# Moving the u/v projection bias from a VectorE add into the PSUM accumulation on TensorE, with a new bias operand prepared during setup

A Trainium2 kernel in raw Bass, reviewed for correctness before it was run.

## The reference

~~~python
import numpy as np
import jax
import jax.numpy as jnp
def _softmax(x, axis=-1):
    return jax.nn.softmax(x, axis=axis)
def _gelu(x):
    return jax.nn.gelu(x, approximate=True)
def _silu(x):
    return jax.nn.silu(x)
def _sigmoid(x):
    return jax.nn.sigmoid(x)
def _layernorm(x, axis=-1, eps=1e-05):
    m = jnp.mean(x, axis=axis, keepdims=True)
    v = jnp.var(x, axis=axis, keepdims=True)
    return (x - m) / jnp.sqrt(v + eps)
def _scatter_add(tgt, idx, src, axis=0):
    return tgt.at[idx].add(src)
def _segment_sum(src, seg, n):
    return jax.ops.segment_sum(src, seg, n)
kernel_name = 'mk_vit_tower_cls_d1_tok_img1024_r4_911b40'
def setup_inputs(seed: int=0):
    np.random.seed(seed)
    _w = jnp.asarray
    def _rec_inputs():
        import jax
        import jax.numpy as jnp
        _rk = jax.random.key(seed)
        x = jax.random.uniform(jax.random.fold_in(_rk, 1), (32, 3, 256, 256), jnp.float32, 0.0, 1)
        cls_tok = 0.02 * jax.random.normal(jax.random.fold_in(_rk, 5), (1, 1, 256), jnp.float32)
        return (x, cls_tok)
    x, cls_tok = _rec_inputs()
    def _L0_tok_setup():
        import jax, jax.numpy as jnp
        import numpy as np
        _GRAY_W = (0.2989, 0.587, 0.114)
        key = jax.random.key(seed)
        x = jax.random.uniform(key, (32, 3, 256, 256), dtype=jnp.float32)
        sx = jnp.array([[-3.0, 0.0, 3.0], [-10.0, 0.0, 10.0], [-3.0, 0.0, 3.0]], dtype=jnp.float32)
        scharr = jnp.stack([sx, sx.T])[:, None, :, :]
        return {'x': x, 'scharr': scharr}
    _L0_tok_all = _L0_tok_setup()
    _L0_tok_in = {k: v for k, v in _L0_tok_all.items() if k in ('scharr',)}
    del _L0_tok_all
    def _L0_attn_setup():
        import jax, jax.numpy as jnp
        import numpy as np
        D_MODEL = 256
        NUM_HEADS = 16
        HEAD_DIM = D_MODEL // NUM_HEADS
        LN_EPS = 1e-05
        def _layernorm(x, gamma, beta):
            mu = jnp.mean(x, axis=-1, keepdims=True)
            var = jnp.mean(jnp.square(x - mu), axis=-1, keepdims=True)
            return (x - mu) * jax.lax.rsqrt(var + LN_EPS) * gamma + beta
        key = jax.random.key(seed)
        ks = jax.random.split(key, 7)
        B, S, D = (2, 512, D_MODEL)
        x = jax.random.normal(ks[0], (B, S, D), dtype=jnp.float32)
        lim1 = 1.0 / np.sqrt(D)
        W1 = jax.random.uniform(ks[1], (D, 4 * D), minval=-lim1, maxval=lim1, dtype=jnp.float32)
        b1 = jax.random.uniform(ks[2], (4 * D,), minval=-lim1, maxval=lim1, dtype=jnp.float32)
        W2 = jax.random.uniform(ks[3], (D, D), minval=-lim1, maxval=lim1, dtype=jnp.float32)
        b2 = jax.random.uniform(ks[4], (D,), minval=-lim1, maxval=lim1, dtype=jnp.float32)
        gamma = jnp.ones((D,), dtype=jnp.float32)
        beta = jnp.zeros((D,), dtype=jnp.float32)
        return {'x': x, 'W1': W1, 'b1': b1, 'W2': W2, 'b2': b2, 'gamma': gamma, 'beta': beta}
    _L0_attn_all = _L0_attn_setup()
    _L0_attn_in = {k: v for k, v in _L0_attn_all.items() if k in ('W1', 'b1', 'W2', 'b2', 'gamma', 'beta')}
    del _L0_attn_all
    def _L0_ffn_setup():
        import jax, jax.numpy as jnp
        import numpy as np
        E, G, TOPK = (32, 16, 2)
        HID, INTER, A_INTER = (256, 512, 128)
        CAP_FACTOR = 1.25
        SCALE = 0.05
        def _stats(x):
            mean = x.mean(-1, keepdims=True)
            std = jnp.std(x, axis=-1, keepdims=True, ddof=1)
            mn = x.min(-1, keepdims=True)
            mx = x.max(-1, keepdims=True)
            l2 = jnp.linalg.norm(x, axis=-1, keepdims=True)
            sp = (jnp.abs(x) < 1e-06).astype(x.dtype).mean(-1, keepdims=True)
            return jnp.concatenate([mean, std, mn, mx, l2, sp], -1)
        key = jax.random.key(seed)
        ks = jax.random.split(key, 8)
        B, N = (4, 256)
        s = lambda k, shape, sc: jax.random.normal(k, shape, jnp.float32) * sc
        return {'x': jax.random.normal(ks[0], (B, N, HID), jnp.float32), 'r1_w': s(ks[1], (HID // 2, HID + 6), 0.02), 'r1_b': jnp.zeros((HID // 2,), jnp.float32), 'r2_w': s(ks[2], (E, HID // 2), 0.02), 'w_up': s(ks[3], (E, 2 * INTER, HID), 0.02), 'w_down': s(ks[4], (E, HID, INTER), 0.02), 'a_up': s(ks[5], (G, 2 * A_INTER, HID), 0.02), 'a_down': s(ks[6], (G, HID, A_INTER), 0.02)}
    _L0_ffn_all = _L0_ffn_setup()
    _L0_ffn_in = {k: v for k, v in _L0_ffn_all.items() if k in ('r1_w', 'r1_b', 'r2_w', 'w_up', 'w_down', 'a_up', 'a_down')}
    del _L0_ffn_all
    return {'x': x, 'cls_tok': cls_tok, 'L0_tok_scharr': _L0_tok_in['scharr'], 'L0_attn_W1': _L0_attn_in['W1'], 'L0_attn_b1': _L0_attn_in['b1'], 'L0_attn_W2': _L0_attn_in['W2'], 'L0_attn_b2': _L0_attn_in['b2'], 'L0_attn_gamma': _L0_attn_in['gamma'], 'L0_attn_beta': _L0_attn_in['beta'], 'L0_ffn_r1_w': _L0_ffn_in['r1_w'], 'L0_ffn_r1_b': _L0_ffn_in['r1_b'], 'L0_ffn_r2_w': _L0_ffn_in['r2_w'], 'L0_ffn_w_up': _L0_ffn_in['w_up'], 'L0_ffn_w_down': _L0_ffn_in['w_down'], 'L0_ffn_a_up': _L0_ffn_in['a_up'], 'L0_ffn_a_down': _L0_ffn_in['a_down']}
def reference(x, cls_tok, L0_tok_scharr, L0_attn_W1, L0_attn_b1, L0_attn_W2, L0_attn_b2, L0_attn_gamma, L0_attn_beta, L0_ffn_r1_w, L0_ffn_r1_b, L0_ffn_r2_w, L0_ffn_w_up, L0_ffn_w_down, L0_ffn_a_up, L0_ffn_a_down):
    import jax
    import jax.numpy as jnp
    def _L0_tok_ref(x, scharr):
        import jax, jax.numpy as jnp
        import numpy as np
        _GRAY_W = (0.2989, 0.587, 0.114)
        w = jnp.asarray(_GRAY_W, dtype=x.dtype)
        gray = jnp.einsum('bchw,c->bhw', x, w)[:, None]
        edges = jax.lax.conv_general_dilated(gray, scharr, window_strides=(1, 1), padding='SAME', dimension_numbers=('NCHW', 'OIHW', 'NCHW'))
        abs_edges = jnp.sqrt(jnp.square(edges))
        edge = abs_edges.sum(axis=1) / 2
        return edge
    def _L0_attn_ref(x, W1, b1, W2, b2, gamma, beta):
        import jax, jax.numpy as jnp
        import numpy as np
        D_MODEL = 256
        NUM_HEADS = 16
        HEAD_DIM = D_MODEL // NUM_HEADS
        LN_EPS = 1e-05
        def _layernorm(x, gamma, beta):
            mu = jnp.mean(x, axis=-1, keepdims=True)
            var = jnp.mean(jnp.square(x - mu), axis=-1, keepdims=True)
            return (x - mu) * jax.lax.rsqrt(var + LN_EPS) * gamma + beta
        B, S, D = x.shape
        H, Dh = (NUM_HEADS, HEAD_DIM)
        x_proj = jax.nn.silu(x @ W1 + b1)
        u, v, q, k = jnp.split(x_proj, 4, axis=-1)
        qh = q.reshape(B, S, H, Dh)
        kh = k.reshape(B, S, H, Dh)
        vh = v.reshape(B, S, H, Dh)
        scores = jnp.einsum('bqhd,bkhd->bhqk', qh, kh)
        attn = jax.nn.silu(scores) / S
        av = jnp.einsum('bhqk,bkhd->bqhd', attn, vh).reshape(B, S, D)
        y = _layernorm(av * u, gamma, beta) @ W2 + b2
        return y
    def _L0_ffn_ref(x, r1_w, r1_b, r2_w, w_up, w_down, a_up, a_down):
        import jax, jax.numpy as jnp
        import numpy as np
        E, G, TOPK = (32, 16, 2)
        HID, INTER, A_INTER = (256, 512, 128)
        CAP_FACTOR = 1.25
        SCALE = 0.05
        def _stats(x):
            mean = x.mean(-1, keepdims=True)
            std = jnp.std(x, axis=-1, keepdims=True, ddof=1)
            mn = x.min(-1, keepdims=True)
            mx = x.max(-1, keepdims=True)
            l2 = jnp.linalg.norm(x, axis=-1, keepdims=True)
            sp = (jnp.abs(x) < 1e-06).astype(x.dtype).mean(-1, keepdims=True)
            return jnp.concatenate([mean, std, mn, mx, l2, sp], -1)
        B, N, C = x.shape
        xf = x.reshape(-1, C)
        T = xf.shape[0]
        cap = int(CAP_FACTOR * T / E)
        ri = jnp.concatenate([xf, _stats(xf)], -1)
        h = jax.nn.gelu(ri @ r1_w.T + r1_b, approximate=False)
        probs = jax.nn.softmax(h @ r2_w.T, -1)
        topp, topi = jax.lax.top_k(probs, TOPK)
        wnorm = topp / topp.sum(-1, keepdims=True)
        eids = jnp.arange(E)
        hit = topi[..., None] == eids
        routed = hit.any(1)
        Wc = jnp.where(hit, wnorm[..., None], 0.0).sum(1)
        score = jnp.where(routed, probs, -jnp.inf)
        idx = jnp.argsort(-score, axis=0)[:cap].T
        valid = jnp.take_along_axis(routed.T, idx, 1)
        w = jnp.take_along_axis(Wc.T, idx, 1) * valid
        xe = xf[idx]
        up = jnp.einsum('eci,eji->ecj', xe, w_up)
        gate, upv = jnp.split(up, 2, axis=-1)
        hact = jax.nn.silu(gate) * upv
        ye = jnp.einsum('ecj,eoj->eco', hact, w_down)
        out = jnp.zeros((T, C), xf.dtype).at[idx.reshape(-1)].add((w[..., None] * ye).reshape(-1, C))
        Wmask = jnp.zeros((T, E), xf.dtype).at[idx, eids[:, None]].add(w)
        gw = SCALE * Wmask.reshape(T, G, E // G).sum(-1)
        aup = jnp.einsum('tc,gjc->tgj', xf, a_up)
        ag, av = jnp.split(aup, 2, axis=-1)
        ah = jax.nn.silu(ag) * av
        ay = jnp.einsum('tgj,goj->tgo', ah, a_down)
        out = out + jnp.einsum('tg,tgo->to', gw, ay)
        return out.reshape(B, N, C)
    h = _L0_tok_ref(x, L0_tok_scharr)
    h = jnp.concatenate([jnp.broadcast_to(cls_tok, (h.shape[0], 1, h.shape[2])), h], axis=1)
    h = h + _L0_attn_ref(_layernorm(h, axis=-1), L0_attn_W1, L0_attn_b1, L0_attn_W2, L0_attn_b2, L0_attn_gamma, L0_attn_beta)
    h = h + _L0_ffn_ref(_layernorm(h, axis=-1), L0_ffn_r1_w, L0_ffn_r1_b, L0_ffn_r2_w, L0_ffn_w_up, L0_ffn_w_down, L0_ffn_a_up, L0_ffn_a_down)
    return h
_drawn_inputs = setup_inputs
def setup_inputs(seed=0):
    import zlib
    import numpy as np
    out = dict(_drawn_inputs(seed))
    spreads = {'L0_attn_gamma': (1.0, 0.2), 'L0_attn_beta': (0.0, 0.4), 'L0_ffn_r1_b': (0.0, 0.8)}
    factors = {'cls_tok': 5.783,
     'L0_attn_b2': 4.421,
     'L0_ffn_r1_w': 8.0,
     'L0_ffn_r2_w': 8.0,
     'L0_ffn_w_up': 8.0,
     'L0_ffn_w_down': 8.0,
     'L0_ffn_a_up': 8.0,
     'L0_ffn_a_down': 8.0}
    for name, (base, spread) in spreads.items():
        noise = np.random.default_rng([zlib.crc32(name.encode()), seed]).standard_normal(out[name].shape)
        drawn = base * np.exp(spread * noise) if base else spread * noise
        out[name] = jnp.asarray(drawn.astype(out[name].dtype))
    for name, factor in factors.items():
        out[name] = (out[name] * factor).astype(out[name].dtype)
    return out
~~~

## The kernel before

This version passed the check below.

Parts that the change does not touch are left out, as marked.

~~~python
from contextlib import ExitStack
import numpy as np
import concourse.bass as bass
from concourse import mybir
P = 128
C3 = 3
D = 256
R = 256
S = R + 1
H = 16
DH = D // H
NE = 32
HID = 128
NST = 8
INTER = 512
AINTER = 128
NG = 16
SLOTS = 384
ROW = 259
LN_EPS = 1e-5
GRAY = (0.2989, 0.587, 0.114)
CAP_FACTOR = 1.25
OOB = 1 << 20
GW = 260
HB = 36
GSZ = GW * (R - 32 + HB)
GTOT = -(-2 * GSZ // P) * P
AW = R + 2
CI = 0
CSH = CI + 128
CMK = CSH + 96
CMV = CMK + 256
CBE = CMV + 512
CLE = CBE + 128
CIE = CLE + 128
CSB = CIE + 32
CTK = CSB + 1
CTJ = CTK + 4
CTM = CTJ + 8
CEM = CTM + 32
CIO = CEM + 96
CTN = CIO + 128
CP1 = CTN + 65
CBH = CP1 + 2
CRS = CBH + 128
CQM = CRS + 1
CE2 = CQM + 8
NC_ = CE2 + 2
def constants(nb):
# ... lines 50 to 80 left out
    c[:, CEM:CEM + 96] = (nb * S + S + p)[:, None] + np.tile(np.arange(3) * P, NE)[None, :]
# ... lines 82 to 88 left out
def build(nc, x, cls_rows, w1, b1uv, b1qk, w2, b2, gb, taps, r1w, r1s, r1b, r2w, wexp, consts, out,
          NB=32, CAP=321):
    f32, f32r, bf16, i32 = mybir.dt.float32, mybir.dt.float32r, mybir.dt.bfloat16, mybir.dt.int32
    ALU, ACT, AX = mybir.AluOpType, mybir.ActivationFunctionType, mybir.AxisListType
    NT = 2 * NB
    NTOK = NB * S
    JN = NB // 4
    CH = JN * S
    ctx = ExitStack()
    with ctx:
        names = set()
        def sb(name, shape, dt=f32):
            return ctx.enter_context(nc.sbuf_tensor(name, shape, dt))
        def sem(name):
            assert name not in names
            names.add(name)
            return ctx.enter_context(nc.semaphore(name))
        def dram(name, shape, dt=f32):
            return nc.dram_tensor(name, shape, dt, kind="Internal").ap()
# ... lines 108 to 110 left out
        cst = sb("cst", [P, NC_])
        ident = cst[:, CI:CI + 128]
        stats8 = sb("stats8", [P, 2, NST])
        n05 = sb("n05", [P, 6])
# ... lines 115 to 119 left out
        def s1(name, shape, dt=f32):
            return ph1.enter_context(nc.sbuf_tensor(name, shape, dt))
        w1s = s1("w1s", [P, 2, 2, 1024], f32r)
        w2s = s1("w2s", [P, 2, 2, D], f32r)
        r1ws = s1("r1ws", [P, 2, 2, HID], f32r)
        r1st = s1("r1st", [96, HID])
        band = s1("band", [3 * HB, 2, 32])
        b1uv_sb = s1("b1uv_sb", [P, 512])
        b1qk_sb = s1("b1qk_sb", [P, 4])
        bias2 = s1("bias2", [P, D])
        kc = s1("kc", [P, 2, 128])
        qc = s1("qc", [P, 2, 8])
        bk4 = s1("bk4", [P, 4])
        cls_s = s1("cls_s", [96, AW], f32r)
        clsav = s1("clsav", [P, 4, NB])
        vc = s1("vc", [96, 4, 128], f32r)
        uvc = s1("uvc", [P, 512])
        ccv = s1("ccv", [P, D])
        halo = [s1(f"halo{i}", [3 * HB, 8, R]) for i in range(2)]
        uvp = s1("uvp", [P, 2, 512])
        stt = s1("stt", [96, D])
        bn = {k: s1("bn" + k, [P, 2, 6]) for k in "azhx"}
        mv = {k: s1("mv" + k, [P, 2, 2]) for k in "azhx"}
        ve = {k: s1("ve" + k, [P, 2]) for k in "azh"}
        rs = {k: s1("rs" + k, [P, 2]) for k in "azh"}
        spare = s1("spare", [1, 1])
        sq = s1("sq", [P, 2, 2])
        ps_all = ctx.enter_context(nc.psum_tensor("ps_s", [P, 2, 2, 2, D], f32))
        ps_s = [ps_all[:, i] for i in range(2)]
        ps_av = [ctx.enter_context(nc.psum_tensor(f"ps_av{i}", [P, 512], f32)) for i in range(2)]
        ps_f = [ctx.enter_context(nc.psum_tensor(f"ps_f{i}", [P, 512], f32)) for i in range(2)]
        def wait(eng, s, value):
            if isinstance(value, int) and value <= 0:
                return
            eng.wait_ge(s, value)
        def mm3(o, lhs, rhs, first, last):
            lh, ll = lhs
            rh, rl = rhs
            nc.tensor.matmul(o, lh, rh, start=first, stop=False)
            nc.tensor.matmul(o, ll, rh, start=False, stop=False)
            return nc.tensor.matmul(o, lh, rl, start=False, stop=last)
        staging = ExitStack()
        stage = staging.enter_context(nc.sbuf_tensor("stage", [P, 6184], f32))
# ... lines 163 to 176 left out
        zeros = staging.enter_context(nc.sbuf_tensor("zeros", [P, GTOT // P], f32))
# ... lines 178 to 180 left out
        with nc.Block() as block:
# ... lines 182 to 211 left out
            def _(dve):
# ... lines 213 to 221 left out
                link(nc.vector.tensor_scalar(ve["z"][:, 0:1], mv["z"][:, 0, 1:2], LN_EPS, None, ALU.add))
                link(nc.vector.tensor_copy(w1s[:, 0, :, :], w1f))
                dve.wait_ge(su_pool, 3)
                link(nc.vector.tensor_scalar(clsn, clsf, mv["z"][:, 0, 0:1], rs["z"][:, 0:1], ALU.subtract, ALU.mult))
                for kt in range(2):
                    nc.vector.tensor_scalar(betaf[:, kt, :], ident, 0.0, gbf[:, 2 + kt:3 + kt], ALU.mult, ALU.add)
                    last = nc.vector.tensor_scalar(w2g[:, kt, :], w2f[:, kt, :], gbf[:, kt:kt + 1], None, ALU.mult)
                link(last)
                nc.vector.tensor_copy(w2s[:, 0, :, :], w2g)
                link(nc.vector.tensor_copy(r1ws[:, 0, :, :], r1f))
                nc.vector.tensor_tensor(w1s[:, 1, :, :], w1f, w1s[:, 0, :, :].bitcast(f32), ALU.subtract)
                nc.vector.tensor_tensor(w2s[:, 1, :, :], w2g, w2s[:, 0, :, :].bitcast(f32), ALU.subtract)
                for dy in range(3):
                    for f in range(2):
                        shift = cst[0:3 * HB, CSH + 32 * dy:CSH + 32 * dy + 32]
                        tap = tapf[:, f * 3 + dy:f * 3 + dy + 1]
                        if dy == 0:
                            last = nc.vector.tensor_scalar(band[:, f, :], shift, tap, None, ALU.mult)
                        else:
                            last = nc.vector.scalar_tensor_tensor(band[:, f, :], shift, tap, band[:, f, :], ALU.mult, ALU.add)
                    link(last)
                link(nc.vector.tensor_tensor(r1ws[:, 1, :, :], r1f, r1ws[:, 0, :, :].bitcast(f32), ALU.subtract))
                dve.wait_ge(su_pe, 1)
                link(nc.vector.tensor_copy(clst, ps_f[0][:, 0:256].rearrange("p (k n) -> p k n", k=2)))
                dve.wait_ge(su_pe, 3)
                nc.vector.tensor_tensor(uvp[:, 0, :], ps_f[1][:, :], b1uv_sb[:, :], ALU.add)
                link(nc.vector.tensor_tensor(bias2[:, :], ps_av[0][:, 0:256], b2f, ALU.add))
                dve.wait_ge(su_act, 1)
                for a in range(2):
                    nc.vector.tensor_scalar(kc[:, a, :], cst[:, CMK + 128 * a:CMK + 128 * a + 128], qkcf[:, 2 + a, 0:1], None, ALU.mult)
                    nc.vector.tensor_scalar(qc[:, a, :], cst[:, CQM:CQM + 8], qkcf[:, a, 0:1], None, ALU.mult)
                    nc.vector.tensor_scalar(bk4[:, 2 * a:2 * a + 2], b1qk_sb[:, 2:4], cst[:, CE2 + a:CE2 + a + 1], None, ALU.mult)
                dve.wait_ge(su_pool, 2)
                link(nc.vector.tensor_tensor(
                    vcf[0:96, :].rearrange("p (e c x) -> p e c x", e=2, c=8)[:, :, :, 0:DH],
                    cst[0:96, CMV:CMV + 512].rearrange("p (e c x) -> p e c x", e=2, c=8)[:, :, :, 0:DH],
                    uvc[0:96, 256:512].rearrange("p (c e d) -> p e c d", e=2, d=DH), ALU.mult))
                link(nc.vector.tensor_copy(vc[:, :, :].rearrange("p t c -> p (t c)"), vcf[0:96, :]))
                vrow = vc[32:64, :, :].rearrange("p t c -> p (t c)")
                nc.vector.tensor_tensor(vrow, vcf[32:64, :], vrow.bitcast(f32), ALU.subtract)
                dve.wait_ge(r1s_loaded, 16)
                nc.vector.tensor_scalar(r1st[:, :], r1st[:, :], cst[0:96, CRS:CRS + 1], None, ALU.mult)
                dve.wait_ge(su_act, 2)
                link(nc.vector.tensor_tensor(ccv[0:32, :].rearrange("p (h d) -> p h d", d=DH),
                                             uvc[0:32, 256:512].rearrange("p (h d) -> p h d", d=DH),
                                             sccf[0:32, :].unsqueeze(2).to_broadcast([32, H, DH]), ALU.mult))
            @block.tensor
            def _(pe):
                pe.wait_ge(su_dve, 5)
                for kt in range(2):
                    last = nc.tensor.transpose(ps_f[0][:, 128 * kt:128 * kt + 128], clsn[:, 128 * kt:128 * kt + 128], ident)
                last.then_inc(su_pe, 1)
                pe.wait_ge(su_dve, 12)
# ... lines 275 to 289 left out
            def _(act):
# ... lines 291 to 294 left out
                act.wait_ge(su_dve, 13)
                nc.scalar.activation(uvc[:, :], uvp[:, 0, :], ACT.Silu).then_inc(su_act, 1)
                act.wait_ge(su_pe, 4)
                nc.scalar.activation(sccf[0:32, :], ps_av[1][0:32, 0:16], ACT.Silu).then_inc(su_act, 1)
        staging.close()
        xb = s1("xb", [P, 2, C3, D])
# ... lines 301 to 308 left out
        k2 = [s1(f"k2{i}", [P, 2, 2, D]) for i in range(2)]
        uv_all = s1("uv", [P, 2, 2, 512])
        uv = [uv_all[:, i] for i in range(2)]
        at = s1("at", [P, 4, 4, 2, AW])
        clc = s1("clc", [96, D])
        avs = s1("avs", [P, 4, AW])
        y = s1("y", [P, 2, D])
        z = s1("z", [P, 2, D])
        zt = s1("zt", [P, 2, 2, D], f32r)
        h2 = s1("h2", [P, 2, D])
        xf = s1("xf", [P, 2, D])
        axf = s1("axf", [P, 2, D])
        xft = s1("xft", [P, 2, 2, D], f32r)
        pre = s1("pre", [P, R])
        x_loaded, gray_a, gray_sum, gray_out = (sem(n) for n in ("x_loaded", "gray_a", "gray_sum", "gray_out"))
        halo_loaded, conv_done, abs_done, h0_done, h0b_done = (sem(n) for n in ("halo_loaded", "conv_done", "abs_done", "h0_done", "h0b_done"))
        stat_a, ve_a, rs_a, xn_done, xt_ps, xt_hi, xt_done = (sem(n) for n in ("stat_a", "ve_a", "rs_a", "xn_done", "xt_ps", "xt_hi", "xt_done"))
        qk_ps, qk_act, uv_ps, uv_sum, uv_act = (sem(n) for n in ("qk_ps", "qk_act", "uv_ps", "uv_sum", "uv_act"))
        cls_ps, cls_act, cls_ready, scores, attn, av_ps, av_out = (sem(n) for n in ("cls_ps", "cls_act", "cls_ready", "scores", "attn", "av_ps", "av_out"))
        cls_kept, avt_ps, y_done = (sem(n) for n in ("cls_kept", "avt_ps", "y_done"))
        stat_z, ve_z, rs_z, z_done, zt_ps, zt_hi, zt_done, w2_ps, h2_done, h2_out = (sem(n) for n in ("stat_z", "ve_z", "rs_z", "z_done", "zt_ps", "zt_hi", "zt_done", "w2_ps", "h2_done", "h2_out"))
        stat_h, ve_h, rs_h, xf_done, xf_out, axf_done = (sem(n) for n in ("stat_h", "ve_h", "rs_h", "xf_done", "xf_out", "axf_done"))
        stat_x, mean_sq, var_sq, sq_root, st_done, st_ps, xft_ps, xft_hi, xft_done, stt_done, r1_ps, pre_done = (sem(n) for n in ("stat_x", "mean_sq", "var_sq", "sq_root", "st_done", "st_ps", "xft_ps", "xft_hi", "xft_done", "stt_done", "r1_ps", "pre_done"))
        pre_out = sem("pre_out")
        bna, bnz, bnh, bnx = (sem(n) for n in ("bna", "bnz", "bnh", "bnx"))
        def has(m):
            return not isinstance(m, int) or 0 <= m < NB
        def steps(eng, body):
            n0, per = 3, 4
            loops = max(0, (NB - 4 - n0) // per)
            for n in range(-3, n0):
                body(n, n % 4)
            if loops > 0:
                with eng.Fori(0, loops) as i:
                    for k in range(per):
                        body(i * per + (n0 + k), (n0 + k) % 4)
            for n in range(n0 + per * loops, NB + 2):
                body(n, n % 4)
        UNITS = ["B0", "A0", "E", "D0", "D1", "G0", "B1", "D2", "A1", "D3", "B2", "B3", "B4", "D4"]
        LAG = {"E": 0, "G": -2, "D": -1, "B": 1, "A": 2}
        READ = {"B0": (xt_done, 1, 1), "E": (cls_act, 1, 1), "D0": (y_done, 2, 1), "D1": (y_done, 2, 2),
                "A0": (abs_done, 2, 1), "G0": (pre_done, 1, 1), "B1": (qk_act, 2, 1), "D2": (zt_done, 1, 1),
                "B2": (qk_act, 2, 2), "A1": (abs_done, 2, 2), "D3": (h2_done, 1, 1),
                "B3": (uv_sum, 2, 1), "B4": (uv_sum, 2, 2), "D4": (xft_done, 1, 1)}
        def bank_free(pe, n, unit):
            k = UNITS.index(unit) - 2
            for _ in range(14):
                step, u = (n, UNITS[k]) if k >= 0 else (n - 1, UNITS[k + 14])
                m = step + LAG[u[0]]
                if has(m):
                    s, per, ev = READ[u]
                    pe.wait_ge(s, m * per + ev)
                    return
                k -= 2
                if k < -14:
                    return
        def bank(unit):
            return ps_f[UNITS.index(unit) % 2]
        images = ExitStack()
        block = images.enter_context(nc.Block())
        @block.tensor
        def _(pe):
            def conv(n, r, m, hf, unit):
                if hf == 0:
                    pe.wait_ge(halo_loaded, 48 * (m + 1))
                bank_free(pe, n, unit)
                for f in range(2):
                    for j in range(4):
                        last = nc.tensor.matmul(bank(unit)[32 * j:32 * j + 32, 256 * f:256 * f + 256], band[:, f, :],
                                                halo[r % 2][:, 4 * hf + j, :], start=True, stop=True)
                last.then_inc(conv_done, 1)
            def transposes(n, unit, src, ready, value, done):
                pe.wait_ge(ready, value)
                bank_free(pe, n, unit)
                for hf in range(2):
                    for kt in range(2):
                        last = nc.tensor.transpose(bank(unit)[:, kt * 256 + hf * 128:kt * 256 + hf * 128 + 128],
                                                   src[:, hf, kt * 128:kt * 128 + 128], ident)
                last.then_inc(done, 1)
            def proj_qk(n, m, kind, unit):
                bank_free(pe, n, unit)
                if kind == 0:
                    pe.wait_ge(xt_done, m + 1)
                for a in range(2):
                    col = 512 + 256 * kind + 128 * a
                    for kt in range(2):
                        last = mm3(bank(unit)[:, 256 * a:256 * a + 256],
                                   (w1s[:, 0, kt, col:col + 128], w1s[:, 1, kt, col:col + 128]),
                                   (xt[:, 0, kt, :], xt[:, 1, kt, :]), kt == 0, kt == 1)
                last.then_inc(qk_ps, 1)
            def proj_uv(n, m, hf, unit):
                bank_free(pe, n, unit)
                for kt in range(2):
                    last = mm3(bank(unit)[:, :],
                               (xt[:, 0, kt, hf * 128:hf * 128 + 128], xt[:, 1, kt, hf * 128:hf * 128 + 128]),
                               (w1s[:, 0, kt, 0:512], w1s[:, 1, kt, 0:512]), kt == 0, kt == 1)
                last.then_inc(uv_ps, 1)
            def cls_scores(n, r, m):
                bank_free(pe, n, "E")
                for a in range(2):
                    nc.tensor.matmul(bank("E")[0:96, 0:256], kc[:, a, 0:96], q2[r % 2][:, a, :], start=a == 0, stop=a == 1)
                mine = bank("E")[:, 256:288].rearrange("p (e a j k) -> p a k e j", e=2, a=2, j=4)
                for a in range(2):
                    for kt in range(2):
                        for e in range(2):
                            last = nc.tensor.matmul(mine[:, a, kt], k2[r % 2][:, e, a, kt * 128:kt * 128 + 128], qc[:, a, :],
                                                    start=e == 0, stop=e == 1)
                last.then_inc(cls_ps, 1)
            def score(n, r, m, t):
                if t == 0:
                    pe.wait_ge(qk_act, 2 * m + 2)
                wait(pe, attn, 8 * m + 2 * t)
                e, a = t // 2, t % 2
                for kt in range(2):
                    for j in range(4):
                        last = nc.tensor.matmul(ps_s[j // 2][:, j % 2, kt, :], k2[r % 2][32 * j:32 * j + 32, e, a, kt * 128:kt * 128 + 128],
                                                q2[r % 2][32 * j:32 * j + 32, a, :], start=True, stop=True)
                last.then_inc(scores, 1)
            def weighted(n, r, m, t):
                if t == 0:
                    pe.wait_ge(cls_ready, m + 1)
                    pe.wait_ge(uv_act, 2 * m + 2)
                pe.wait_ge(attn, 8 * m + 2 * t + 2)
                wait(pe, av_out, 4 * m + t - 1)
# ... lines 433 to 455 left out
            def router_pre(n, e):
                pe.wait_ge(xft_done, e + 1)
                pe.wait_ge(stt_done, e + 1)
                o = bank("G0")[:, 0:256]
                for kt in range(2):
                    mm3(o, (r1ws[:, 0, kt, :], r1ws[:, 1, kt, :]), (xft[:, 0, kt, :], xft[:, 1, kt, :]), kt == 0, False)
                nc.tensor.matmul(o, r1st[:, :], stt[:, :], start=False, stop=True).then_inc(r1_ps, 1)
            def proj_out(n, d):
                pe.wait_ge(zt_done, d + 1)
# ... lines 465 to 519 left out
        def _(act):
            def body(n, r):
                a, b, c, d, e, gm = n + 2, n + 1, n, n - 1, n - 2, n + 3
                def silu_scores(t):
                    act.wait_ge(scores, 4 * c + t + 1)
                    wait(act, av_ps, 4 * (c - 1) + t + 1)
                    for i in range(2):
                        nc.scalar.activation(at[:, t, 2 * i:2 * i + 2, :, 0:R].rearrange("p j k q -> p (j k) q"),
                                             ps_s[i][:, :, :, :].rearrange("p j k q -> p (j k) q"), ACT.Silu).then_inc(attn, 1)
                def abs_edges(hf):
                    act.wait_ge(conv_done, 2 * a + hf + 1)
                    wait(act, h0_done, 2 * a + hf - 1)
                    nc.scalar.activation(edge[:, hf, :, :].rearrange("p f q -> p (f q)"), bank(("A0", "A1")[hf])[:, :], ACT.Abs).then_inc(abs_done, 1)
                def silu_q():
                    act.wait_ge(qk_ps, 2 * b + 1)
                    for t in range(2):
                        last = nc.scalar.activation(q2[(r + 1) % 2][:, t, :], bank("B1")[:, 256 * t:256 * t + 256], ACT.Silu,
                                                    bias=b1qk_sb[:, t:t + 1])
                    last.then_inc(qk_act, 1)
                def silu_k():
                    act.wait_ge(qk_ps, 2 * b + 2)
                    for t in range(2):
                        for par in range(2):
                            last = nc.scalar.activation(k2[(r + 1) % 2][:, par, t, :], bank("B2")[:, 256 * t:256 * t + 256], ACT.Silu,
                                                        bias=bk4[:, 2 * par + t:2 * par + t + 1], scale=cst[:, CE2 + par:CE2 + par + 1])
                    last.then_inc(qk_act, 1)
                def silu_uv(hf):
                    act.wait_ge(uv_sum, 2 * b + hf + 1)
                    wait(act, y_done, 2 * b - 2)
                    wait(act, av_ps, 4 * (b - 1))
                    nc.scalar.activation(uv[(r + 1) % 2][:, hf, :], uvp[:, hf, :], ACT.Silu).then_inc(uv_act, 1)
                def av_copy(t):
                    act.wait_ge(av_ps, 4 * c + t + 1)
                    if t == 0:
                        wait(act, avt_ps, 2 * c)
                        wait(act, cls_kept, c)
                    nc.scalar.activation(avs[:, t, 0:R + 1], ps_av[t % 2][:, 0:R + 1], ACT.Copy).then_inc(av_out, 1)
                def turned_hi(dst, unit, ready, read, free, m, done):
                    act.wait_ge(ready, m + 1)
                    wait(act, read, free)
                    nc.scalar.activation(dst[:, 0, :, :].rearrange("p k t -> p (k t)"), bank(unit)[:, :], ACT.Copy).then_inc(done, 1)
                if has(b):
                    turned_hi(xt, "B0", xt_ps, uv_ps, 2 * b, b, xt_hi)
                if has(c):
                    silu_scores(0)
                if has(a):
                    abs_edges(0)
                if has(c):
                    act.wait_ge(cls_ps, c + 1)
                    wait(act, av_ps, 4 * c)
                    wait(act, cls_ready, c)
                    nc.scalar.activation(cls_s[:, 0:R], bank("E")[0:96, 0:256], ACT.Silu)
                    nc.scalar.activation(clc[64:96, :], bank("E")[64:96, 0:256], ACT.Silu)
                    nc.scalar.activation(at[:, :, :, :, R].rearrange("p t j k -> p (t j k)"), bank("E")[:, 256:288], ACT.Silu).then_inc(cls_act, 1)
                    silu_scores(1)
                if has(gm):
# ... lines 576 to 581 left out
                if has(e):
                    act.wait_ge(r1_ps, e + 1)
                    wait(act, pre_out, 16 * e)
                    nc.scalar.activation(pre[:, :], bank("G0")[:, 0:256], ACT.Copy).then_inc(pre_done, 1)
                if has(c):
                    av_copy(0)
# ... lines 588 to 614 left out
        def _(dve):
# ... lines 616 to 625 left out
            def normalise(dst, src, k, done):
                nc.vector.tensor_scalar(dst[:, 0, :], src[:, 0, :], mv[k][:, 0, 0:1], rs[k][:, 0:1], ALU.subtract, ALU.mult)
                nc.vector.tensor_scalar(dst[:, 1, :], src[:, 1, :], mv[k][:, 1, 0:1], rs[k][:, 1:2], ALU.subtract,
                                        ALU.mult).then_inc(done, 1)
            def turned_lo(dst, src, hi, m, done):
                dve.wait_ge(hi, m + 1)
                nc.vector.tensor_tensor(dst[:, 1, :, :].rearrange("p k t -> p (k t)"), src,
                                        dst[:, 0, :, :].rearrange("p k t -> p (k t)").bitcast(f32), ALU.subtract).then_inc(done, 1)
            def body(n, r):
                a, b, c, d, e, gm = n + 2, n + 1, n, n - 1, n - 2, n + 3
                def edges(hf):
                    dve.wait_ge(abs_done, 2 * a + hf + 1)
                    if hf == 0:
                        wait(dve, h0b_done, a)
                    nc.vector.tensor_tensor(h0[:, hf, :], edge[:, hf, 0, :], edge[:, hf, 1, :], ALU.add).then_inc(h0_done, 1)
                def gated(hf):
                    dve.wait_ge(avt_ps, 2 * d + hf + 1)
                    nc.vector.tensor_tensor(
                        y[:, hf, :].rearrange("p (c e d) -> p e c d", e=2, d=DH),
                        bank(("D0", "D1")[hf])[:, :].rearrange("p (e c x) -> p e c x", e=2, c=8)[:, :, :, 0:DH],
                        uv[(r - 1) % 2][:, hf, 0:256].rearrange("p (c e d) -> p e c d", e=2, d=DH),
                        ALU.mult).then_inc(y_done, 1)
                def biased(hf):
                    dve.wait_ge(uv_ps, 2 * b + hf + 1)
                    wait(dve, uv_act, 2 * b + hf - 1)
                    nc.vector.tensor_tensor(uvp[:, hf, :], bank(("B3", "B4")[hf])[:, :], b1uv_sb[:, :], ALU.add).then_inc(uv_sum, 1)
                if has(b):
                    turned_lo(xt, bank("B0")[:, :], xt_hi, b, xt_done)
                if has(a):
                    edges(0)
                if has(c):
                    dve.wait_ge(cls_act, c + 1)
                    nc.vector.tensor_tensor(cls_s[64:96, 0:R], clc[64:96, :], cls_s[64:96, 0:R].bitcast(f32),
                                            ALU.subtract).then_inc(cls_ready, 1)
                if has(d):
                    gated(0)
                    gated(1)
                if has(e):
                    dve.wait_ge(st_ps, e + 1)
                    nc.vector.tensor_copy(stt[0:NST, :], bank("G0")[0:NST, 256:512]).then_inc(stt_done, 1)
                if has(d):
                    dve.wait_ge(y_done, 2 * d + 2)
# ... lines 668 to 680 left out
                if has(d):
                    turned_lo(zt, bank("D2")[:, :], zt_hi, d, zt_done)
                    dve.wait_ge(w2_ps, d + 1)
                    dve.wait_ge(h0b_done, d + 1)
                    wait(dve, h2_out, 32 * d)
                    nc.vector.tensor_tensor(h2[:, :, :], bank("D3")[:, :].rearrange("p (a q) -> p a q", a=2), h0b[(r - 1) % 4][:, :, :],
                                            ALU.add).then_inc(h2_done, 1)
                    dve.wait_ge(h2_done, d + 1)
                    norm_stats(h2, "h", bnh, stat_h, ve_h, LN_EPS, d)
                if has(a):
                    edges(1)
                    dve.wait_ge(h0_done, 2 * a + 2)
                    norm_stats(h0, "a", bna, stat_a, ve_a, LN_EPS, a)
                if has(d):
                    dve.wait_ge(rs_h, d + 1)
                    wait(dve, xft_ps, d)
                    wait(dve, xf_out, 32 * d)
                    normalise(xf, h2, "h", xf_done)
                if has(b):
                    biased(0)
                if has(a):
                    dve.wait_ge(rs_a, a + 1)
                    wait(dve, xt_ps, a)
                    normalise(xn, h0, "a", xn_done)
                if has(d):
                    dve.wait_ge(xf_done, d + 1)
                    norm_stats(xf, "x", bnx, stat_x, None, 0.0, d)
                    wait(dve, st_ps, d)
                    nc.vector.tensor_copy(stats8[:, :, 0:1], mv["x"][:, :, 0:1])
                    nc.vector.tensor_tensor(sq[:, :, 1:2], mv["x"][:, :, 0:1], mv["x"][:, :, 0:1], ALU.mult)
                    nc.vector.tensor_scalar(sq[:, :, 0:1], mv["x"][:, :, 1:2], float(D) / (D - 1), None, ALU.mult).then_inc(mean_sq, 1)
                    nc.vector.tensor_reduce(stats8[:, :, 2:3], xf[:, :, :], AX.X, ALU.min)
                    dve.wait_ge(mean_sq, d + 1)
                    nc.vector.tensor_tensor(sq[:, :, 1:2], sq[:, :, 1:2], mv["x"][:, :, 1:2], ALU.add).then_inc(var_sq, 1)
                if has(b):
                    biased(1)
                if has(d):
                    turned_lo(xft, bank("D4")[:, :], xft_hi, d, xft_done)
                    nc.vector.tensor_reduce(stats8[:, :, 3:4], xf[:, :, :], AX.X, ALU.max)
                    dve.wait_ge(axf_done, d + 1)
                    for hf in range(2):
                        nc.vector.tensor_scalar(axf[:, hf, :], axf[:, hf, :], 1e-6, None, ALU.is_lt, ALU.add,
                                                accum_out=stats8[:, hf, 5:6])
                    dve.wait_ge(sq_root, d + 1)
                    nc.vector.tensor_copy(stats8[:, :, 1:2], sq[:, :, 0:1])
                    nc.vector.tensor_scalar(stats8[:, :, 4:5], sq[:, :, 1:2], float(D) ** 0.5, None, ALU.mult).then_inc(st_done, 1)
                if has(c):
                    dve.wait_ge(av_out, 4 * c + 4)
                    mine = clsav[:, :, c] if isinstance(c, int) else clsav[:, :, bass.ds(c, 1)].rearrange("p t o -> p (t o)")
                    nc.vector.tensor_copy(mine, avs[:, :, R]).then_inc(cls_kept, 1)
            steps(dve, body)
# ... lines 732 to 804 left out
        TI = 2 * JN
        NQ = NT + 1
# ... lines 807 to 815 left out
        B = slice(0, NB)
        clsr = h0[:, 0, :]
        by_image = token_rows[0:NTOK, :].rearrange("(b s) w -> b s w", s=S)
        Z_, ZT_, VH_, XF_, SQ_, ST_, XT_, PRE_ = 6, 8, 11, 12, 16, 19, 21, 22
# ... lines 820 to 902 left out
        def _(pe):
# ... lines 904 to 925 left out
            pe.wait_ge(ct_dve, ST_)
            nc.tensor.transpose(ps_av[0][0:NST, 0:128], stats8[:, 0, :], ident).then_inc(ct_pe, 1)
            logits(2)
            pe.wait_ge(ct_dve, XT_)
            for kt in range(2):
                mm3(ps_f[1][:, 256:384], (r1ws[:, 0, kt, :], r1ws[:, 1, kt, :]), (xft[:, 0, kt, 0:128], xft[:, 1, kt, 0:128]), kt == 0, False)
            nc.tensor.matmul(ps_f[1][:, 256:384], r1st[:, :], stt[:, 0:128], start=False, stop=True).then_inc(ct_pe, 1)
            logits(3)
            pe.wait_ge(hid_act, 5)
# ... lines 935 to 937 left out
        WAU = 2 * 2 * INTER
        WDN = WAU + 2 * 2 * AINTER
        WCOL = WDN + 5 * D
        WMID = WDN // 2
        raw_stack = ExitStack()
        raw = [raw_stack.enter_context(nc.sbuf_tensor(f"raw{i}", [P, WCOL], f32)) for i in range(2)]
# ... lines 944 to 946 left out
        def s2(name, shape, dt=f32):
            return router.enter_context(nc.sbuf_tensor(name, shape, dt))
# ... lines 949 to 967 left out
        HW = NQ * 3 * NE // 2
# ... lines 969 to 997 left out
        SCALE = float(1 << 60)
        BITS = 31
        BODY = 5
        SCA = CH * 3 // 8
        SCV = CH - SCA
        D_PRE, D_LOG, D_SCO, D_SE, D_SEA = 1, 3, 21, 22, 24
        PER = 6
        D_CNT = D_SEA + PER * BITS + 1
        D_SEL, D_V = D_CNT + 4, D_CNT + 8
        D_HOT = D_V + 6
        P_SE, P_SEC = 1, 2
        P_CNT, P_SEL, P_V, P_INV = (P_SEC + BITS + k for k in (1, 2, 3, 4))
# ... lines 1010 to 1042 left out
        def _(pe):
# ... lines 1044 to 1048 left out
            pe.wait_ge(rt_dve, D_SE)
            nc.tensor.matmul(ps_s[0][:, 0, 0, 0:JN], clsk[0:32, :], cst[0:32, CTJ:CTJ + JN], start=True, stop=True).then_inc(rt_pe, 1)
            def total(b):
                pe.wait_ge(rt_dve, b * PER + (D_SEA + 1))
                nc.tensor.matmul(ps_s[1][:, 0, 0, 0:1], cst[:, CBE:CBE + 128], cnt[:, 0:1], start=True, stop=False)
                pe.wait_ge(signs, b + 1)
                nc.tensor.matmul(ps_s[1][:, 0, 0, 0:1], cst[:, CBH:CBH + 128], cnt_act[:, 0:1], start=False, stop=True).then_inc(rt_pe, 1)
            total(0)
            with pe.Fori(0, (BITS - 1) // BODY) as i:
# ... lines 1058 to 1060 left out
            nc.tensor.matmul(ps_s[1][:, 0, 0, 0:1], cst[:, CBE:CBE + 128], cnt[:, 1:2], start=True, stop=True)
            nc.tensor.matmul(ps_s[1][:, 0, 0, 1:2], cst[:, CLE:CLE + 128], cnt[:, 2:3], start=True, stop=True).then_inc(rt_pe, 1)
            pe.wait_ge(rt_dve, D_SEL)
            nc.tensor.matmul(ps_s[1][:, 0, 0, 2:3], cst[:, CLE:CLE + 128], cnt[:, 3:4], start=True, stop=True).then_inc(rt_pe, 1)
            pe.wait_ge(rt_dve, D_V)
            for i in range(TI):
                at_ = S * (i // 2) + 1 + 128 * (i % 2)
                nc.tensor.transpose(tiles((4 * i) // 32, 32)[:, (4 * i) % 32:(4 * i) % 32 + 4, :].rearrange("p c e -> p (c e)"),
                                    level[:, at_:at_ + 128], ident)
            nc.tensor.matmul(ps_av[0][0:NB, 0:NE], clsk[:, 0:NB], cst[:, CBE:CBE + NE], start=True, stop=True).then_inc(rt_pe, 1)
            for k in range(2):
                pe.wait_ge(rt_dve, D_HOT + 2 * k + 2)
# ... lines 1073 to 1208 left out
        CW = CAP + CAP % 2
        slot_tiles = [(s0, min(P, CW - s0)) for s0 in range(0, CW, P)]
        ST = len(slot_tiles)
        experts = ExitStack()
        def s3(name, shape, dt=f32):
            return experts.enter_context(nc.sbuf_tensor(name, shape, dt))
# ... lines 1215 to 1229 left out
        UPP, DNP = 4, 2
        WPC = WDN // UPP
# ... lines 1232 to 1321 left out
        def _(act):
            def gate(n, r, j):
                act.wait_ge(up_ps, 5 * n + j + 1)
                wait(act, h_done, 5 * n + j - 1)
                b = (5 * r + j) % 2
                nc.scalar.activation(sg[b][:, :], ps_s[b][:, 0, :, :].rearrange("p k q -> p (k q)")[:, 0:CW], ACT.Silu).then_inc(gate_act, 1)
            def split_up(m, r, k):
                if not there(m):
# ... lines 1330 to 1384 left out
        def _(dve):
# ... lines 1386 to 1397 left out
            def hidden_lo(n, r, j):
# ... lines 1399 to 1403 left out
                dve.wait_ge(h_hi, 5 * n + j + 1)
                nc.vector.tensor_tensor(hs[r][:, 1, j, :], hm[b][:, :], hs[r][:, 0, j, :].bitcast(f32), ALU.subtract).then_inc(h_lo, 1)
            def split_lo(piece, done, ready, count, r):
                lo, hi = piece
                dve.wait_ge(ready, count)
                nc.vector.tensor_tensor(wlo[r][:, lo:hi], raw[r][:, lo:hi], whi[r][:, lo:hi].bitcast(f32), ALU.subtract).then_inc(done, 1)
            def row_weight(m, r):
                dve.wait_ge(xe_load[r], load_count(m, r, 16 * ST))
# ... lines 1412 to 1452 left out
        def _(pool):
            last_row = pool.to_reg(NTOK + SLOTS - 1)
            def gather(m):
# ... lines 1456 to 1460 left out
                for st, (s0, w) in enumerate(slot_tiles):
                    nc.gpsimd.indirect_dma_start(
                        out=xe[r][0:w, st, :], out_offset=None, in_=token_rows,
                        in_offset=bass.IndirectOffsetOnAxis(ap=slot_token[0:w, 3 * m + st:3 * m + st + 1], axis=0),
                        bounds_check=last_row, oob_is_err=True).then_inc(xe_load[r], 16)
            for i in range(2):
                last = nc.gpsimd.memset(xe[i][64:P, ST - 1, :], 0.0)
# ... lines 1468 to 1503 left out
def kernel(x, cls_tok, L0_tok_scharr, L0_attn_W1, L0_attn_b1, L0_attn_W2, L0_attn_b2, L0_attn_gamma, L0_attn_beta,
# ... lines 1505 to 1513 left out
    for name, a in laid.items():
        arrays[f"in_{name}"] = a
        args.append(nc.dram_tensor(f"in_{name}", a.shape, mybir.dt.from_np(a.dtype), kind="ExternalInput").ap())
    args.append(nc.dram_tensor("out_rows", [nb * S + SLOTS, D], mybir.dt.float32, kind="ExternalOutput").ap())
# ... lines 1518 to 1521 left out
~~~

## The change

The u/v projection used to leave PSUM through a VectorE add of `b1uv_sb` into `uvp`, after which ScalarE applied Silu. The change puts the bias in PSUM: each `proj_uv` opens its group with `ones.T @ uvb`, where row 0 of `uvb` holds the f32r-rounded bias and row 1 the remainder, so the sum keeps the precision of the hi/lo split. ScalarE then reads the bank directly. The two `biased` passes and the semaphore `uv_sum` disappear, which takes two [128, 512] operations per image off VectorE.

~~~diff
--- before.py
+++ after.py
@@ -136,8 +136,10 @@
         uvc = s1("uvc", [P, 512])
         ccv = s1("ccv", [P, D])
         halo = [s1(f"halo{i}", [3 * HB, 8, R]) for i in range(2)]
         uvp = s1("uvp", [P, 2, 512])
+        uvb = s1("uvb", [P, 512], f32r)
+        ones = s1("ones", [P, 128], f32r)
         stt = s1("stt", [96, D])
         bn = {k: s1("bn" + k, [P, 2, 6]) for k in "azhx"}
         mv = {k: s1("mv" + k, [P, 2, 2]) for k in "azhx"}
         ve = {k: s1("ve" + k, [P, 2]) for k in "azh"}
@@ -244,13 +246,19 @@
                 dve.wait_ge(su_pe, 1)
                 link(nc.vector.tensor_copy(clst, ps_f[0][:, 0:256].rearrange("p (k n) -> p k n", k=2)))
                 dve.wait_ge(su_pe, 3)
                 nc.vector.tensor_tensor(uvp[:, 0, :], ps_f[1][:, :], b1uv_sb[:, :], ALU.add)
+                nc.vector.tensor_scalar(ones[:, :], ident, 0.0, 1.0, ALU.mult, ALU.add)
+                nc.vector.tensor_copy(uvb[:, :], b1uv_sb[:, :])
                 link(nc.vector.tensor_tensor(bias2[:, :], ps_av[0][:, 0:256], b2f, ALU.add))
                 dve.wait_ge(su_act, 1)
                 for a in range(2):
                     nc.vector.tensor_scalar(kc[:, a, :], cst[:, CMK + 128 * a:CMK + 128 * a + 128], qkcf[:, 2 + a, 0:1], None, ALU.mult)
                     nc.vector.tensor_scalar(qc[:, a, :], cst[:, CQM:CQM + 8], qkcf[:, a, 0:1], None, ALU.mult)
+                    if a == 0:
+                        nc.vector.tensor_tensor(uvp[:, 1, :], b1uv_sb[:, :], uvb[:, :].bitcast(f32), ALU.subtract)
+                    else:
+                        nc.vector.tensor_scalar(uvp[:, 1, :], uvp[:, 1, :], ident[:, 1:2], None, ALU.mult)
                     nc.vector.tensor_scalar(bk4[:, 2 * a:2 * a + 2], b1qk_sb[:, 2:4], cst[:, CE2 + a:CE2 + a + 1], None, ALU.mult)
                 dve.wait_ge(su_pool, 2)
                 link(nc.vector.tensor_tensor(
                     vcf[0:96, :].rearrange("p (e c x) -> p e c x", e=2, c=8)[:, :, :, 0:DH],
@@ -258,8 +266,9 @@
                     uvc[0:96, 256:512].rearrange("p (c e d) -> p e c d", e=2, d=DH), ALU.mult))
                 link(nc.vector.tensor_copy(vc[:, :, :].rearrange("p t c -> p (t c)"), vcf[0:96, :]))
                 vrow = vc[32:64, :, :].rearrange("p t c -> p (t c)")
                 nc.vector.tensor_tensor(vrow, vcf[32:64, :], vrow.bitcast(f32), ALU.subtract)
+                nc.vector.scalar_tensor_tensor(uvb[:, :], uvb[:, :].bitcast(f32), ident[:, 0:1], uvp[:, 1, :], ALU.mult, ALU.add)
                 dve.wait_ge(r1s_loaded, 16)
                 nc.vector.tensor_scalar(r1st[:, :], r1st[:, :], cst[0:96, CRS:CRS + 1], None, ALU.mult)
                 dve.wait_ge(su_act, 2)
                 link(nc.vector.tensor_tensor(ccv[0:32, :].rearrange("p (h d) -> p h d", d=DH),
@@ -322,9 +331,9 @@
         pre = s1("pre", [P, R])
         x_loaded, gray_a, gray_sum, gray_out = (sem(n) for n in ("x_loaded", "gray_a", "gray_sum", "gray_out"))
         halo_loaded, conv_done, abs_done, h0_done, h0b_done = (sem(n) for n in ("halo_loaded", "conv_done", "abs_done", "h0_done", "h0b_done"))
         stat_a, ve_a, rs_a, xn_done, xt_ps, xt_hi, xt_done = (sem(n) for n in ("stat_a", "ve_a", "rs_a", "xn_done", "xt_ps", "xt_hi", "xt_done"))
-        qk_ps, qk_act, uv_ps, uv_sum, uv_act = (sem(n) for n in ("qk_ps", "qk_act", "uv_ps", "uv_sum", "uv_act"))
+        qk_ps, qk_act, uv_ps, uv_act = (sem(n) for n in ("qk_ps", "qk_act", "uv_ps", "uv_act"))
         cls_ps, cls_act, cls_ready, scores, attn, av_ps, av_out = (sem(n) for n in ("cls_ps", "cls_act", "cls_ready", "scores", "attn", "av_ps", "av_out"))
         cls_kept, avt_ps, y_done = (sem(n) for n in ("cls_kept", "avt_ps", "y_done"))
         stat_z, ve_z, rs_z, z_done, zt_ps, zt_hi, zt_done, w2_ps, h2_done, h2_out = (sem(n) for n in ("stat_z", "ve_z", "rs_z", "z_done", "zt_ps", "zt_hi", "zt_done", "w2_ps", "h2_done", "h2_out"))
         stat_h, ve_h, rs_h, xf_done, xf_out, axf_done = (sem(n) for n in ("stat_h", "ve_h", "rs_h", "xf_done", "xf_out", "axf_done"))
@@ -348,9 +357,9 @@
         LAG = {"E": 0, "G": -2, "D": -1, "B": 1, "A": 2}
         READ = {"B0": (xt_done, 1, 1), "E": (cls_act, 1, 1), "D0": (y_done, 2, 1), "D1": (y_done, 2, 2),
                 "A0": (abs_done, 2, 1), "G0": (pre_done, 1, 1), "B1": (qk_act, 2, 1), "D2": (zt_done, 1, 1),
                 "B2": (qk_act, 2, 2), "A1": (abs_done, 2, 2), "D3": (h2_done, 1, 1),
-                "B3": (uv_sum, 2, 1), "B4": (uv_sum, 2, 2), "D4": (xft_done, 1, 1)}
+                "B3": (uv_act, 2, 1), "B4": (uv_act, 2, 2), "D4": (xft_done, 1, 1)}
         def bank_free(pe, n, unit):
             k = UNITS.index(unit) - 2
             for _ in range(14):
                 step, u = (n, UNITS[k]) if k >= 0 else (n - 1, UNITS[k + 14])
@@ -397,12 +406,13 @@
                                    (xt[:, 0, kt, :], xt[:, 1, kt, :]), kt == 0, kt == 1)
                 last.then_inc(qk_ps, 1)
             def proj_uv(n, m, hf, unit):
                 bank_free(pe, n, unit)
+                nc.tensor.matmul(bank(unit)[:, :], ones[:, :], uvb[:, :], start=True, stop=False)
                 for kt in range(2):
                     last = mm3(bank(unit)[:, :],
                                (xt[:, 0, kt, hf * 128:hf * 128 + 128], xt[:, 1, kt, hf * 128:hf * 128 + 128]),
-                               (w1s[:, 0, kt, 0:512], w1s[:, 1, kt, 0:512]), kt == 0, kt == 1)
+                               (w1s[:, 0, kt, 0:512], w1s[:, 1, kt, 0:512]), False, kt == 1)
                 last.then_inc(uv_ps, 1)
             def cls_scores(n, r, m):
                 bank_free(pe, n, "E")
                 for a in range(2):
@@ -543,12 +553,12 @@
                             last = nc.scalar.activation(k2[(r + 1) % 2][:, par, t, :], bank("B2")[:, 256 * t:256 * t + 256], ACT.Silu,
                                                         bias=bk4[:, 2 * par + t:2 * par + t + 1], scale=cst[:, CE2 + par:CE2 + par + 1])
                     last.then_inc(qk_act, 1)
                 def silu_uv(hf):
-                    act.wait_ge(uv_sum, 2 * b + hf + 1)
+                    act.wait_ge(uv_ps, 2 * b + hf + 1)
                     wait(act, y_done, 2 * b - 2)
                     wait(act, av_ps, 4 * (b - 1))
-                    nc.scalar.activation(uv[(r + 1) % 2][:, hf, :], uvp[:, hf, :], ACT.Silu).then_inc(uv_act, 1)
+                    nc.scalar.activation(uv[(r + 1) % 2][:, hf, :], bank(("B3", "B4")[hf])[:, :], ACT.Silu).then_inc(uv_act, 1)
                 def av_copy(t):
                     act.wait_ge(av_ps, 4 * c + t + 1)
                     if t == 0:
                         wait(act, avt_ps, 2 * c)
@@ -644,12 +654,8 @@
                         y[:, hf, :].rearrange("p (c e d) -> p e c d", e=2, d=DH),
                         bank(("D0", "D1")[hf])[:, :].rearrange("p (e c x) -> p e c x", e=2, c=8)[:, :, :, 0:DH],
                         uv[(r - 1) % 2][:, hf, 0:256].rearrange("p (c e d) -> p e c d", e=2, d=DH),
                         ALU.mult).then_inc(y_done, 1)
-                def biased(hf):
-                    dve.wait_ge(uv_ps, 2 * b + hf + 1)
-                    wait(dve, uv_act, 2 * b + hf - 1)
-                    nc.vector.tensor_tensor(uvp[:, hf, :], bank(("B3", "B4")[hf])[:, :], b1uv_sb[:, :], ALU.add).then_inc(uv_sum, 1)
                 if has(b):
                     turned_lo(xt, bank("B0")[:, :], xt_hi, b, xt_done)
                 if has(a):
                     edges(0)
@@ -695,10 +701,8 @@
                     dve.wait_ge(rs_h, d + 1)
                     wait(dve, xft_ps, d)
                     wait(dve, xf_out, 32 * d)
                     normalise(xf, h2, "h", xf_done)
-                if has(b):
-                    biased(0)
                 if has(a):
                     dve.wait_ge(rs_a, a + 1)
                     wait(dve, xt_ps, a)
                     normalise(xn, h0, "a", xn_done)
@@ -711,10 +715,8 @@
                     nc.vector.tensor_scalar(sq[:, :, 0:1], mv["x"][:, :, 1:2], float(D) / (D - 1), None, ALU.mult).then_inc(mean_sq, 1)
                     nc.vector.tensor_reduce(stats8[:, :, 2:3], xf[:, :, :], AX.X, ALU.min)
                     dve.wait_ge(mean_sq, d + 1)
                     nc.vector.tensor_tensor(sq[:, :, 1:2], sq[:, :, 1:2], mv["x"][:, :, 1:2], ALU.add).then_inc(var_sq, 1)
-                if has(b):
-                    biased(1)
                 if has(d):
                     turned_lo(xft, bank("D4")[:, :], xft_hi, d, xft_done)
                     nc.vector.tensor_reduce(stats8[:, :, 3:4], xf[:, :, :], AX.X, ALU.max)
                     dve.wait_ge(axf_done, d + 1)
~~~

## The check

The check is the build for the chip, then a run in the instruction-level simulator with its race detector on. The run must end, and the outputs must be finite and agree with the reference within bounds. The ways it can end:

A. it passes
B. a data race: two accesses to the same memory (SBUF, PSUM or DRAM) that nothing orders, a PSUM bank conflict among them
C. a semaphore race: a wait that different increments can meet, or an increment or clear that is not ordered with a wait and can change what the wait sees
D. deadlock or hang: instructions wait on each other for ever, whether the build finds the cycle, the simulator stops, or the run times out
E. NaN or inf turns up in an output or on the way
F. wrong values: finite, but they differ from the reference by more than the check allows
G. a read of memory that was never written or still holds another tile's data, or an access out of bounds
H. the build refuses the kernel: no space, an operand or instruction that the hardware rules do not allow, or a check of the builder such as low-precision accumulation
I. the chip stops the program with an error

## The review, before the run

**Building `uvb` during setup (least trust).** The VectorE chain has four dependent steps.
1. `tensor_copy(uvb, b1uv_sb)` stands before `link(... bias2 ...)`.
2. In trip a=0, `uvp[:, 1, :] = b1uv_sb - uvb`.
3. In trip a=1, `uvp[:, 1, :] *= ident[:, 1:2]`, in place.
4. `scalar_tensor_tensor(uvb, ...)` comes after `link(vcf)` and `link(vc)`.

The body of `link` is not shown. The counts fit one `su_dve` increment per call: clsn is 5, clst 12, bias2 13, matching the waits by PE and ScalarE. The back-to-back `band` chain makes sense only if `link` also waits. On that reading, 1→2 is ordered by the bias2 link and 3→4 by the vcf link.

Nothing orders 2→3. Between them run `bk4` (a=0), `kc` (a=1) and `qc` (a=1), with no `link` and no wait. `dve.wait_ge(su_act, 1)` is before both and `dve.wait_ge(su_pool, 2)` after both. Step 3 reads and rewrites the 512 columns that step 2 wrote.

The Trainium skill's VectorE page says the pipeline drain does not make a same-engine read-after-write safe without a semaphore. It also reports that one intervening operation removed the stale read in its measurements. The silicon would therefore probably give right values, but a detector that works from semaphores has no edge here.

The older code never relies on distance. `mean_sq` is waited on although two operations stand between the write and the read of `sq[:, :, 1:2]`. `y_done`, `h0_done`, `h2_done` and `xf_done` are likewise waited on by VectorE itself.

**Contents of `uvb`.** `b1uv_sb` is the same on every partition. Row 0 is hi·1 + lo·0, row 1 is hi·0 + lo, and all other rows are zero. `ones` is ident·0 + 1, so the product is hi + lo in every output row. No partition is left unwritten.

**Accumulation flags.** The bias matmul has `start=True` over the full 512-column bank. Both `mm3` calls now pass `first=False`, and only the last product has `stop=True`. The single start clears the whole bank, so this is sound.

**Banks.** B3 is unit 11 (`ps_f[1]`) and B4 is unit 12 (`ps_f[0]`). ScalarE is now their last reader, and `READ` names `uv_act` with 2m+1 and 2m+2, one increment per half. D4 waits for B3's value and the next step's B0 for B4's. No PSUM conflict shows.

**Deadlock.** D4 on PE now needs `silu_uv(0)` of the same step. This blocks only if ScalarE reaches something that depends on D4, or on PE work after D4, before `silu_uv(0)`. That call order is not shown; unit order would put it first. The remaining waits, `y_done >= 2b-2` and `av_ps >= 4(b-1)`, refer to PE and VectorE work on images up to b-2, which does not need the new bias matmul of image b.

**Reuse of `uv`.** The slot for image b last served b-2. The unchanged `y_done` and `av_ps` waits cover both of its readers.

**Setup to image loop.** `uvb` and `ones` are written before the final `link(ccv)` in the setup block, and PE reads them in the next block. `uvp[:, 0, :]`, which ScalarE reads during setup, does not overlap `uvp[:, 1, :]`.

**Space and rules.** The addition is 2,560 bytes per partition. A rough total for the image phase is about 170 KiB, which fits. Both new matmul operands are written through f32r tiles, and all operands of the new VectorE instructions start at partition 0.

**Numerics.** The bias error is that of rounding the remainder to f32r, which is negligible. A flipped routing choice is unlikely.

**Leftover names.** `uv_sum` is gone from every visible use.

Chances: A 0.32, B 0.53, C 0.01, D 0.07, E 0.01, F 0.03, G 0.01, H 0.02, I 0.00.

Forecast: B

## The result

The version failed with a data race.

~~~text
RaceCondition: Single-core race (core 0)
READ(uvp) without proper synchronization with prior op WRITE(uvp) which is DVE instruction #29, but this READ is only synchronized with DVE instructions through #26.
Prior Instruction I-132 : DVE TensorTensor out=[dt.float32@uvp_set+512:[[1024, 128], [1, 512]]] in=[dt.float32@b1uv_sb_set:[[512, 128], [1, 512]], dt.float32@uvb_set:[[512, 128], [1, 512]]] op=AluOpType.subtract 
Current Instruction I-136 : DVE TensorScalarPtr out=[dt.float32@uvp_set+512:[[1024, 128], [1, 512]]] in=[dt.float32@uvp_set+512:[[1024, 128], [1, 512]], dt.float32@cst_set+1:[[1755, 128], [1, 1]]] op0=AluOpType.mult reverse0=False op1=AluOpType.bypass reverse1=False apply_transpose=False is_tensor_scalar_addr=False is_scalar_tensor_tensor=False is_tensor_tensor_scan=False negate_second_output=False 
~~~

## The repair

A later version passed the same check. Against the failing version:

~~~diff
--- before.py
+++ after.py
@@ -250,26 +250,25 @@
                 nc.vector.tensor_scalar(ones[:, :], ident, 0.0, 1.0, ALU.mult, ALU.add)
                 nc.vector.tensor_copy(uvb[:, :], b1uv_sb[:, :])
                 link(nc.vector.tensor_tensor(bias2[:, :], ps_av[0][:, 0:256], b2f, ALU.add))
                 dve.wait_ge(su_act, 1)
                 for a in range(2):
                     nc.vector.tensor_scalar(kc[:, a, :], cst[:, CMK + 128 * a:CMK + 128 * a + 128], qkcf[:, 2 + a, 0:1], None, ALU.mult)
                     nc.vector.tensor_scalar(qc[:, a, :], cst[:, CQM:CQM + 8], qkcf[:, a, 0:1], None, ALU.mult)
                     if a == 0:
                         nc.vector.tensor_tensor(uvp[:, 1, :], b1uv_sb[:, :], uvb[:, :].bitcast(f32), ALU.subtract)
-                    else:
-                        nc.vector.tensor_scalar(uvp[:, 1, :], uvp[:, 1, :], ident[:, 1:2], None, ALU.mult)
                     nc.vector.tensor_scalar(bk4[:, 2 * a:2 * a + 2], b1qk_sb[:, 2:4], cst[:, CE2 + a:CE2 + a + 1], None, ALU.mult)
                 dve.wait_ge(su_pool, 2)
                 link(nc.vector.tensor_tensor(
                     vcf[0:96, :].rearrange("p (e c x) -> p e c x", e=2, c=8)[:, :, :, 0:DH],
                     cst[0:96, CMV:CMV + 512].rearrange("p (e c x) -> p e c x", e=2, c=8)[:, :, :, 0:DH],
                     uvc[0:96, 256:512].rearrange("p (c e d) -> p e c d", e=2, d=DH), ALU.mult))
+                nc.vector.tensor_scalar(uvp[:, 1, :], uvp[:, 1, :], ident[:, 1:2], None, ALU.mult)
                 link(nc.vector.tensor_copy(vc[:, :, :].rearrange("p t c -> p (t c)"), vcf[0:96, :]))
                 vrow = vc[32:64, :, :].rearrange("p t c -> p (t c)")
                 nc.vector.tensor_tensor(vrow, vcf[32:64, :], vrow.bitcast(f32), ALU.subtract)
                 nc.vector.scalar_tensor_tensor(uvb[:, :], uvb[:, :].bitcast(f32), ident[:, 0:1], uvp[:, 1, :], ALU.mult, ALU.add)
                 dve.wait_ge(r1s_loaded, 16)
                 nc.vector.tensor_scalar(r1st[:, :], r1st[:, :], cst[0:96, CRS:CRS + 1], None, ALU.mult)
                 dve.wait_ge(su_act, 2)
                 link(nc.vector.tensor_tensor(ccv[0:32, :].rearrange("p (h d) -> p h d", d=DH),
                                              uvc[0:32, 256:512].rearrange("p (h d) -> p h d", d=DH),
~~~

## Which parts matter

Each of these was run through the same check:

- only the part of the repair at lines 259 to 260 (from `else:`) of the failing version: gave wrong values ("output 0 (32, 257, 256): relative error 3.371e-02 (under 2e-2 is asked for); farthest at (1, 163, 255): 6.104081630706787 for 68.68285369873047")
- only the part of the repair at lines 267 to 267 (from `link(nc.vector.tensor_copy(vc[:, :, :].rearrange("p t c -> p (t c)"), `) of the failing version: failed with a data race, as before

## Why

**The fault.** Two VectorE instructions touch `uvp[:, 1, :]` in successive trips of the setup loop, and no semaphore stands between them.

- Trip a=0 writes the remainder: `nc.vector.tensor_tensor(uvp[:, 1, :], b1uv_sb[:, :], uvb[:, :].bitcast(f32), ALU.subtract)`.
- Trip a=1 reads it and overwrites it: `nc.vector.tensor_scalar(uvp[:, 1, :], uvp[:, 1, :], ident[:, 1:2], None, ALU.mult)`.

**Tying the message to the code.** I-132 is the subtract into `uvp_set+512`, that is, slot 1 of a 1024-element row. After it come `bk4` of a=0, `kc` of a=1 and `qc` of a=1, which are 133, 134 and 135. I-136 is the multiply, with `cst_set+1` as its scalar, which is `ident[:, 1:2]`.

The detector calls the subtract DVE instruction #29. Counting back, `qc` of a=0 is #28, `kc` of a=0 is #27, and the `bias2` add is #26. So the last VectorE work known to be complete at the multiply is `link(... bias2 ...)`, together with the `su_act` wait that follows it. From #27 onward nothing is waited on until `dve.wait_ge(su_pool, 2)`, which is after the loop. The multiply's read of #29's output therefore has no edge, whatever the program order and the three instructions between.

**The repair.** It moves the multiply out of the loop, to between `link(vcf ...)` and `link(nc.vector.tensor_copy(vc...))`. The chain becomes subtract, link on `vcf`, multiply, link on the `vc` copy, `scalar_tensor_tensor` into `uvb`. Each step of `uvp[:, 1, :]` now has a link between it and the next. The body of `link` is left out above. That the repaired order passes is the evidence that a link orders later VectorE work after earlier work.

This is a cure: it places an existing completion wait between the write and the read, and the arithmetic is unchanged.

**Both halves are needed, as the part runs decide.**

- Only removing the `else:` branch ended the race report but gave wrong values. Without the mask the remainder stays on all 128 partitions. The `ones` matmul sums 128 rows, so the bias becomes about hi + 128·lo in place of hi + lo (one lo less if row 0 rounds back to hi when written as f32r).
- Only adding the multiply at the new place still raced as before, because the unordered one was still in the loop. The second multiply by a 0/1 column would be harmless.

The first of these runs got as far as comparing outputs, so it met no other race on the way. The accumulation change in `proj_uv`, the `READ` entries and the ScalarE read of the bank are untouched by the repair, which passes. They have no part in the fault.

**Not settled.** How a bias error of about 127 remainders grows to 6.10 against 68.68 at one output is not shown. A changed routing choice is possible, but no run isolates it.

## On a chip

Possibly no harm in practice: the Trainium skill's VectorE page says the pipeline drain does not make a same-engine read-after-write safe, but in its measurements one intervening VectorE instruction removed the stale read, and here three intervene. Those measurements used other instructions and shapes, and this kernel is not shown on a chip, so correct values there would rest on spacing and not on any ordering.

## The review in hindsight

The forecast was right, and so was the place. The deciding step was listing the four dependent writes and reads of `uvp[:, 1, :]` and `uvb`, then asking for each pair which wait lies between them: "Nothing orders 2→3. Between them run `bk4` (a=0), `kc` (a=1) and `qc` (a=1), with no `link` and no wait." The tool's I-132 and I-136 are that pair with exactly those three instructions between.

Comparing with the older code also helped. The wait on `mean_sq` before a read of `sq`, with only two instructions between the write and that read, suggested that this kernel does not rely on distance.

The review had to infer what `link` does, and said so. For 1→2 it leaned on that inference alone. The visible path through `act.wait_ge(su_dve, 13)` and `dve.wait_ge(su_act, 1)` supports the same edge, if `bias2` is the thirteenth link as the review counted. That did not affect the outcome.

## What to carry to other kernels

When a chain of dependent VectorE instructions is threaded into existing setup code, write down every producer and consumer pair and name the semaphore wait between them. Program order and unrelated instructions in between are no edge for the race detector, and the VectorE page does not accept the drain as one. When a step must move to gain an ordering, move it and do not drop it: here deleting the mask ended the race report and gave wrong values, while adding a second copy left the race in place.
